# A change to a kernel

A Trainium2 kernel in raw Bass. Each change is traced through the code before it is run; then its result is given, and at the end why.

## The inputs

From the reference program:

~~~python
kernel_name = 'mk_metaformer_d2_conv_nchw128_r4_d44d09'
~~~

The reference program's inputs, by name, type and shape:

~~~text
x: float32 [8, 32, 24, 24]
L0_conv_W_trans: float32 [96, 32]
L0_ffn_gate_w: float32 [16, 32]
L0_ffn_gate_b: float32 [16]
L0_ffn_weight1: float32 [16, 33, 128]
L0_ffn_weight2: float32 [16, 129, 32]
L1_conv_Wconv: float32 [32, 32]
L1_conv_bconv: float32 [32]
L1_conv_Wa: float32 [81, 81]
L1_conv_ba: float32 [81]
L1_conv_Wb: float32 [81, 81]
L1_conv_bb: float32 [81]
L1_conv_Wc: float32 [81, 81]
L1_conv_bc: float32 [81]
L1_ffn_ffn_w1: float32 [33, 19, 32, 128]
L1_ffn_ffn_b1: float32 [33, 19, 128]
L1_ffn_ffn_w2: float32 [33, 19, 128, 32]
L1_ffn_ffn_b2: float32 [33, 19, 32]
L1_ffn_wq: float32 [33, 19, 32, 32]
L1_ffn_wk: float32 [33, 19, 32, 32]
L1_ffn_wv: float32 [33, 19, 32, 32]
L1_ffn_wo: float32 [33, 19, 32, 32]
L1_ffn_attn_mask: bool [33, 19]
L1_ffn_ffn_mask: bool [33, 19]
~~~

## The kernel

This version passes the check below. Parts that the changes do not touch are left out, as marked.

~~~python
from contextlib import ExitStack
import concourse.bass as bass
import numpy as np
from concourse import mybir
B, C, HH, WW = 8, 32, 24, 24
S = HH * WW
P = 128
TB = P // C
T = B // TB
HS = S // 2
HEADS, HD, NBR = 4, C // 4, 9
PW = WW + 2
QS = S // 4
TRI = 3
E_, H1, K_ = 16, 128, 8
SC_, NCH = 96, S // 96
FULL, TAIL = S // P, S % P
R, NP = 9, 3
R2, NPT = R * R, NP * NP
RV = HH // NP
V2 = RV * RV
BAND = NP * V2
GRP = P // NPT
NGRP = -(-B * C // GRP)
GW = GRP * NPT
ALL = NGRP - 1
END = B * C - ALL * GRP
GW_END = END * NPT
GV, GV_END = GW + V2, GW_END + V2
NB_, NOPS = 33, 19
MWORDS = -(-NB_ * NOPS // 4)
NONE = 4 * 1000
INV = 1.0 / R
_COLS = [("idn", P), ("cen", P), ("mean", T * 32), ("heads", T * P), ("hsum", T * 32), ("own", B), ("blk", GV), ("blk_end", GV_END),
# ... lines 35 to 39 left out
NCST = _o
# ... lines 41 to 43 left out
    def put(name, a):
        t[:a.shape[0], OFF[name][0]:OFF[name][0] + a.shape[1]] = a
# ... lines 46 to 72 left out
def row_table():
    return 4 * np.arange(NB_ * NOPS, dtype=np.float32)[None, :]
def metaformer(nc, x, L0_conv_W_trans, L0_ffn_gate_w, L0_ffn_gate_b, L0_ffn_weight1, L0_ffn_weight2,
# ... lines 76 to 79 left out
    ALU, ACT, AX = mybir.AluOpType, mybir.ActivationFunctionType, mybir.AxisListType
    ctx = ExitStack()
    with ctx:
        def sb(name, shape, dt=f32):
            return ctx.enter_context(nc.sbuf_tensor(name, shape, dt))
        def sem(name):
            return ctx.enter_context(nc.semaphore(name))
        cst = sb("cst", [P, NCST])
        def con(name, rows=P, first=0):
            return cst[first:first + rows, OFF[name][0]:OFF[name][1]]
        idn = con("idn")
# ... lines 91 to 106 left out
        conv_bd = sb("conv_bd", [P, P])
# ... lines 108 to 129 left out
        ew2_sum = sb("ew2_sum", [P, E_])
        eb2_sum = sb("eb2_sum", [E_, 1])
        hid_x = sb("hid_x", [H1, E_, 32])
        eout_bd = sb("eout_bd", [P, 2, B, C])
        wa = sb("wa", [R2, V2 + 1])
        wb = sb("wb", [R2, V2 + 1])
        wc = sb("wc", [R2, V2 + 1])
        wcT = sb("wcT", [P, V2])
        mab = sb("mab", [P, P])
        bc_rows = sb("bc_rows", [V2, B * C])
        xT = sb("xT", [P, B * C * NPT])
        uT = prods[:, 0, 0:7, :].rearrange("k n s -> k (n s)")
        gram = sb("gram", [GW, NGRP, GV])
        yvT = prods[0:V2, 1, 4:8, :].rearrange("k n s -> k (n s)")
        h = sb("h", [P, T, S])
        x3b = sb("x3b", [P, T, S])
        fw1 = sb("fw1", [P, H1])
        fw2 = sb("fw2", [H1, C])
        fb1 = sb("fb1", [H1, 1])
# ... lines 149 to 160 left out
        both = sb("both", [1, NB_ * NOPS])
# ... lines 162 to 187 left out
        PS = ctx.enter_context(nc.psum_tensor("PS", [P, 8, 512], f32))
        x_ld = [sem(f"x_ld{i}") for i in range(3)]
        c0_in, c1_in, c2_in, gb_ld, w_ld, wconv_ld, ew_ld, mask_ld, out_st = (
            sem(n) for n in ("c0_in", "c1_in", "c2_in", "gb_ld", "w_ld", "wconv_ld", "ew_ld", "mask_ld", "out_st"))
# ... lines 192 to 212 left out
        pT_done, xT_rdy, u_done, u_rdy, gram_done, gram_rdy, cval_rdy, yv_done, yv_rdy, back_done = (
            sem(n) for n in ("pT_done", "xT_rdy", "u_done", "u_rdy", "gram_done", "gram_rdy", "cval_rdy", "yv_done",
                             "yv_rdy", "back_done"))
        late_rdy, next_rdy, h_upd, row_done, ctl_step, ctrl_rdy, fw_ld, aw_ld = (
            sem(n) for n in ("late_rdy", "next_rdy", "h_upd", "row_done", "ctl_step", "ctrl_rdy", "fw_ld", "aw_ld"))
        fw1_ld, fb1_ld, fb2_ld, x3b_rdy, fw_free, z_done, fin_rdy = (
            sem(n) for n in ("fw1_ld", "fb1_ld", "fb2_ld", "x3b_rdy", "fw_free", "z_done", "fin_rdy"))
        f1_done, relu_act, relu_dve, tok1_done, tok_relu, tok_done, tok_rdy, pool_steps = (
            sem(n) for n in ("f1_done", "relu_act", "relu_dve", "tok1_done", "tok_relu", "tok_done", "tok_rdy",
                             "pool_steps"))
        wc_rep = sem("wc_rep")
        waited, wide_first = sem("waited"), sem("wide_first")
        at_pe, at_dve, at_act = (sem(n) for n in ("at_pe", "at_dve", "at_act"))
        def half(t, first=0, step=2):
            return PS[:, first + step * t:first + step * t + 2, 0:HS]
        def quarters(a, t):
            return a[:, t, 0:S].rearrange("p (q s) -> p q s", q=4)
        def wide(i, t):
            if i == 3:
                return PS[:, VB[i] + 2 * t:VB[i] + 2 * t + 2, 0:HS].rearrange("p b (q s) -> p b q s", q=2)
            return PS[:, VB[i]:VB[i] + 4, t * QS:(t + 1) * QS]
        def wide_out(i, t, q):
            if i == 3:
                return PS[:, VB[i] + 2 * t + q // 2, (q % 2) * QS:(q % 2 + 1) * QS]
            return PS[:, VB[i] + q, t * QS:(t + 1) * QS]
        def wide_of(i, a, t):
            if i == 3:
                return a[:, t, 0:S].rearrange("p (b q s) -> p b q s", b=2, q=2)
            return quarters(a, t)
        def band_of(t, q):
            return cst[32 * q:32 * q + 32, OFF["heads"][0] + P * t:OFF["heads"][0] + P * (t + 1)]
        XB, VB = ((0, 2), (2, 0), (0, 6), (0, 2)), (4, 4, 2, 4)
        def cut(a, t):
            return a[:, t, 0:S].rearrange("p (g s) -> p g s", g=2)
        def patches(a, i):
            return a.rearrange("p (r i c j) -> p i j r c", r=RV, i=NP, c=RV)[:, i, :, :, :]
        def band(first, i):
            return PS[:, first + i // 2, (i % 2) * BAND:(i % 2 + 1) * BAND].rearrange("p (j r c) -> p j r c", j=NP, r=RV)
        def piece(i, t, g):
            if i != 2:
                return PS[:, XB[i][t] + g, 0:HS], slice(g * HS, (g + 1) * HS)
            return PS[:, XB[i][t] + g, 0:(2 - g) * BAND], slice(2 * g * BAND, (2 + g) * BAND)
        def rows24(a):
            return a.rearrange("p g (r c) -> p g r c", c=WW)
        def inner(a, t):
            return a[:, t, 1:1 + HH, 1:1 + WW].rearrange("p (g r) c -> p g r c", g=2)
        QKV = [(0, 0, 0), (1, 0, 2), (0, 1, 4), (1, 1, 6), (2, 0, 0), (2, 1, 4)]
        Q_BANK = 0
        SCORE = (2, 3, 6)
        WT, WG = HS, HS + 96
        RING = ((0, 1), (4, 5), (6, 7))
        SUM_BANK = 7
        NDVE = 6
        GROUPS = T * NBR // TRI
        def ring(p):
            return RING[p % len(RING)]
        def taps(a, t, q, dy):
            v = a[:, t, 6 * q + dy:6 * q + dy + 6, 0:WW]
            return bass.AP(v.tensor, v.offset, [v.ap[0], [1, TRI], [PW, 6], [1, WW]])
        QUADS = [(g, min(4, NGRP - g)) for g in range(0, NGRP, 4)]
        GRAM_BANK = [2, 4, 6, 2, 4]
        YV_BANK = [0, 1, 6, 7, 2]
        BACK_BANK = [0, 4]
        PICK_BANK = (7, 2)
        PROB_BANK = 2
        HID_BANK, EOUT_BANK = 4, 5
        SLOT = (0, 4)
        Z_BANK = (0, 6)
        WIDE_ORDER = ([(t, q) for t in range(T) for q in range(4)],
                      [(0, 0), (0, 2), (1, 1), (1, 3), (0, 1), (0, 3), (1, 0), (1, 2)])
        TOK = (4, 0)
        NHALF = 2 * T
        PAIRS = -(-NPT // 2)
        APE_I, ADVE_I, AACT_I = 3, 7, 1
        APE_B, ADVE_B, AACT_B = 2 + NCH * APE_I, 3 + NCH * ADVE_I, NCH * AACT_I
        FW_DMAS = 16 * 2
        ADVE_R = 1 + B * ADVE_B
        def pool_src(j, e):
            a = PS[j * C:(j + 1) * C, 3, e * B + j:e * B + j + 1]
            return bass.AP(a.tensor, a.offset, [a.ap[0], [TB * B, TB], [P + TB, T]])
        def pool_dst(j, e):
            a = pool_bd[e * C:(e + 1) * C, :, :].rearrange("c g (e t b) -> c e b g t", e=TB, t=T)
            return a[:, e, j, :, :]
        def gate_cols(j):
            a = gate_bd[j * C:(j + 1) * C, 0, j:j + 1]
            return bass.AP(a.tensor, a.offset, [a.ap[0], [P + TB, T], [B, E_]])
        def hid_cells():
            a = hid_x[:, 0, 0:B]
            return bass.AP(a.tensor, a.offset, [a.ap[0], [TB * 32, TB], [32 + B, TB], [1, B]])
        def flat2(a):
            return a.rearrange("p (g s) -> p g s", g=2)
        x_sem = (None, x1_rdy, x2_rdy, x3_rdy)
        y_sem = (y_rdy, y_rdy, y_rdy, h_upd)
        def pair(i):
            return min(2, NPT - 2 * i)
        def runs(a, i):
            return a[:, 0:ALL * GW].rearrange("k (g q) -> k g q", q=GW)[:, :, 2 * i * GRP:(2 * i + pair(i)) * GRP]
        def u_runs(i):
            return uT[:, 0:ALL * GV].rearrange("k (g q) -> k g q", q=GV)[:, :, 2 * i * GRP:(2 * i + pair(i)) * GRP]
        def u_tail(i):
            return uT[:, ALL * GV + 2 * i * END:ALL * GV + (2 * i + pair(i)) * END]
        def gram_cells(k, n):
            return PS[0:GW, GRAM_BANK[k]:GRAM_BANK[k] + n // 2, 0:2 * GV].rearrange("p b (g c) -> p b g c", g=2)
        def by_patch(a, i):
            return a[:, 0:ALL * GW].rearrange("k (g p j) -> k p g j", g=ALL, p=NPT)[:, 2 * i:2 * i + pair(i), :, :]
        def tail(a, i):
            return a[:, ALL * GW + 2 * i * END:ALL * GW + (2 * i + pair(i)) * END]
        def gw_of(g):
            return GW if g < NGRP - 1 else GW_END
        def wait_for(eng, signal, value):
            eng.wait_ge(signal, value)
            if not isinstance(value, int):
                eng.sem_inc(waited, 1)
        def band_add(vec, t, i):
            px = slice(i * BAND, (i + 1) * BAND)
            return vec.tensor_tensor(patches(y[:, t, :], i), xs[3][:, t, px].rearrange("p (j r c) -> p j r c", j=NP, r=RV),
                                     h[:, t, px].rearrange("p (j r c) -> p j r c", j=NP, r=RV), ALU.add)
        def final_add(vec, t):
            for i in range(NP):
                last = band_add(vec, t, i)
            last.then_inc(fin_rdy, 1)
        block = ctx.enter_context(nc.Block())
        @block.sync
        def _(sp):
# ... lines 337 to 342 left out
            sp.dma_start(cst[:, OFF["hsum"][0]:], consts[:, OFF["hsum"][0]:]).then_inc(c2_in, 16)
            sp.dma_start(gb[:, :], L0_ffn_gate_b.rearrange("(e o) -> e o", o=1).to_broadcast([E_, B]).unsqueeze(2)).then_inc(gb_ld, 16)
            sp.dma_start(mask32[0:1, 0, :], L1_ffn_attn_mask).then_inc(mask_ld, 16)
            sp.dma_start(mask32[0:1, 1, :], L1_ffn_ffn_mask).then_inc(mask_ld, 16)
            sp.dma_start(rowc[:, :], row_codes).then_inc(mask_ld, 16)
            for i, (w, b) in enumerate(((L1_conv_Wa, L1_conv_ba), (L1_conv_Wb, L1_conv_bb), (L1_conv_Wc, L1_conv_bc))):
                dst = (wa, wb, wc)[i]
                sp.dma_start(dst[:, 0:V2].rearrange("o (r c) -> o r c", r=RV),
                             w.rearrange("o (r c) -> o r c", r=R)[:, 0:RV, 0:RV]).then_inc(wconv_ld, 16)
                sp.dma_start(dst[:, V2:V2 + 1], b.rearrange("(p o) -> p o", o=1)).then_inc(wconv_ld, 16)
            sp.dma_start(bc_rows[:, :].rearrange("k (b c) -> k b c", c=C),
                         L1_conv_bconv.partition_broadcast(V2).unsqueeze(1).to_broadcast([V2, B, C])).then_inc(wconv_ld, 16)
            for e in range(TB):
                sp.dma_start(ew1[e * C:(e + 1) * C, :, :],
                             L0_ffn_weight1[e::TB, 0:C, :].rearrange("g c h -> c g h")).then_inc(ew_ld, 16)
            sp.dma_start(eb1[:, :], L0_ffn_weight1[:, C, :]).then_inc(ew_ld, 16)
            sp.dma_start(ew2[:, :, 0, :], L0_ffn_weight2[:, 0:H1, :].rearrange("e h c -> h e c")).then_inc(ew_ld, 16)
            sp.dma_start(eb2[:, 0, :], L0_ffn_weight2[:, H1, :]).then_inc(ew_ld, 16)
            steps, cr, row_no = (sp.alloc_register(n) for n in ("sp_steps", "sp_code", "sp_row"))
            sp.reg_mov(steps, 0)
            sp.wait_ge(border0, 1)
            sp.wait_ge(ctrl_rdy, 1)
            sp.reg_load(cr, ctrl[0:1, 0:1])
            with sp.While(lambda: sp.snap(cr) < NONE):
# ... lines 367 to 369 left out
                def of_step(w):
                    if len(w.shape) == 4:
                        return w.rearrange("b o c d -> (b o) c d")[bass.ds(rw, 1), :, :].rearrange("o c d -> (o c) d")
                    return w.rearrange("b o c -> (b o) c")[bass.ds(rw, 1), :].rearrange("o c -> c o")
# ... lines 374 to 376 left out
                with sp.If((c_ & 1) > 0):
                    wait_for(sp, fw_free, sp.snap(steps, min_val=0, max_val=NB_) + 1)
                    sp.dma_start(fw1[:, :],
                                 of_step(L1_ffn_ffn_w1).unsqueeze(0).to_broadcast([TB, C, H1])).then_inc(fw1_ld, 16)
                    sp.dma_start(fb1[:, :], of_step(L1_ffn_ffn_b1)).then_inc(fb1_ld, 16)
                    sp.dma_start(fw2[:, :], of_step(L1_ffn_ffn_w2)).then_inc(fw_ld, 16)
                    sp.dma_start(fb2_row[:, :], of_step(L1_ffn_ffn_b2).rearrange("c o -> o c")).then_inc(fw_ld, 16)
                    sp.dma_start(fb2[:, :], of_step(L1_ffn_ffn_b2).unsqueeze(0).to_broadcast([TB, C, 1])).then_inc(fb2_ld, 16)
                sp.reg_add(steps, steps, 1)
                wait_for(sp, ctrl_rdy, sp.snap(steps) + 1)
# ... lines 387 to 393 left out
        def _(pool):
# ... lines 395 to 399 left out
            nc.gpsimd.memset(gate_bd[:, :, :], 0.0)
            nc.gpsimd.memset(conv_bd[:, :], 0.0).then_inc(bd_zero, 1)
            nc.gpsimd.memset(kpad[:, :, :, :], 0.0)
            nc.gpsimd.memset(pool_bd[:, :, :], 0.0)
# ... lines 404 to 409 left out
            pool.wait_ge(xT_ones, 1)
            nc.gpsimd.memset(xT[V2:P, :], 0.0).then_inc(xT_ones, 1)
            pool.wait_ge(xT_ones, 2)
            nc.gpsimd.memset(xT[V2:V2 + 1, :], 1.0).then_inc(xT_ones, 1)
            pool.wait_ge(xT_ones, 3)
            for t in range(T):
# ... lines 416 to 426 left out
            def tap(n):
                return prods[:, n // NBR, n % NBR, :]
            def into(a, b):
                return nc.gpsimd.tensor_tensor(tap(a), tap(a), tap(b), ALU.add).then_inc(padd_rdy, 1)
            pool.wait_ge(tap_rdy, 4)
            into(0, 1)
# ... lines 433 to 449 left out
            for t, parts, full in ((0, (0, 2, 3, 6, 8), x1_half), (1, (9, 12, 14, 15), x1_rdy)):
                total = xs[1][:, t, :]
                nc.gpsimd.tensor_tensor(total, x_in[:, t, :], tap(parts[0]), ALU.add).then_inc(x1_part, 1)
                for n in parts[1:]:
                    done += 1
# ... lines 455 to 457 left out
            def x2_sum():
                pool.wait_ge(x1_half, 1)
                pool.wait_ge(x1_rdy, 1)
                for t in range(T):
                    pool.wait_ge(scat_copied, t + 1)
                    for i in range(NP):
                        px = xs[2][:, t, i * BAND:(i + 1) * BAND].rearrange("p (j r c) -> p j r c", j=NP, r=RV)
                        last = nc.gpsimd.tensor_tensor(px, px, patches(xs[1][:, t, :], i), ALU.add)
                    last.then_inc(x2_rdy, 1)
# ... lines 467 to 490 left out
        def _(pe):
            def keep_clock(n, bank, width=HS):
                for i in range(n):
                    nc.tensor.matmul(PS[:, bank, 0:width], sq[:, 0, 0:P], sq[:, 0, 0:width], start=True, stop=True)
            def centre(i, src, t):
                for g in range(2):
                    pe.wait_ge(*((x_ld[(g, 2)[t]], 16) if i == 0 else (x_sem[i], t + 1)))
                    nc.tensor.matmul(PS[:, XB[i][t] + g, 0:HS], con("cen"), cut(src, t)[:, g, :],
                                     start=True, stop=True).then_inc(xc_rdy, 1)
            def variances(i):
                mean = con("mean").rearrange("p (t m) -> p t m", t=T)
                for t in range(T):
                    for q in range(4):
                        if q % 2 == 0:
                            pe.wait_ge(sq_rdy, 2 * (T * i + t) + q // 2 + 1)
                        last = nc.tensor.matmul(PS[32 * q:32 * q + 32, VB[i], 0:QS], mean[:, t, :], sq[:, t, q * QS:(q + 1) * QS],
                                                start=(t == 0), stop=(t == T - 1), skip_group_check=True)
                last.then_inc(var_rdy, 1)
                if i != 2:
                    keep_clock(2, VB[i] + 1)
                    keep_clock(1, VB[i] + 1, 96)
# ... lines 512 to 524 left out
            def layernorm(i, src):
                for t in range(T):
                    centre(i, src, t)
                variances(i)
                widen(i)
# ... lines 530 to 542 left out
            def qkv_product(i):
                w, t, bank = QKV[i]
                pe.wait_ge(y_rdy, t + 1)
                if i == 0:
                    pe.wait_ge(wT_copied, 2)
                if i == 1:
                    pe.wait_ge(xc_copied, T)
                if i >= 4:
                    pe.wait_ge(prod_rdy, NDVE * (i - 3))
                for g in range(2):
                    last = nc.tensor.matmul(PS[:, bank + g, 0:HS], qkv_bd[:, w, :], cut(y, t)[:, g, :], start=True, stop=True)
                last.then_inc(qkv_done, 1)
# ... lines 555 to 580 left out
            def sums(m):
                pe.wait_ge(sexp_rdy, m + 1)
                for n in range(m * TRI, (m + 1) * TRI):
                    last = nc.tensor.matmul(PS[:, SUM_BANK, 0:QS], idn, att[:, n, :], start=(n == 0), stop=(n == NBR - 1),
                                            skip_group_check=True)
                if m == NBR // TRI - 1:
                    last.then_inc(ssum_rdy, 1)
            def add_in(t, src, first=False, last=False):
                for g in range(2):
                    done = nc.tensor.matmul(PS[:, XB[1][t] + g, 0:HS], con("cen"), src[:, g * HS:(g + 1) * HS],
                                            start=first, stop=last, skip_group_check=True)
                    if last:
                        done.then_inc(xc_rdy, 1)
            def add_tap(n, last=False):
                add_in(n // NBR, prods[:, n // NBR, n % NBR, :], last=last)
            def spreads(g):
                t, m = divmod(g, NBR // TRI)
                pe.wait_ge(*((norm_dve, 1) if m == 0 else (norm_pool, m)))
                for h in range(2):
                    if g >= 2 or g + h == 2:
                        pe.wait_ge(tap_rdy, 4 * g - 2)
                    for q in (2 * h, 2 * h + 1):
                        last = nc.tensor.matmul(PS[:, ring(2 * g + h)[q % 2], 0:TRI * QS], band_of(t, q),
                                                attn[32 * q:32 * q + 32, m * TRI:(m + 1) * TRI, :], start=True, stop=True)
                    last.then_inc(spread_rdy, 1)
# ... lines 606 to 639 left out
            def preload(t):
                for i in range(NP):
                    nc.tensor.matmul(band(XB[2][t], i), idn, patches(xc[:, t, :], i), start=(i % 2 == 0), stop=False,
                                     skip_group_check=True)
# ... lines 644 to 678 left out
            def scatter(t, kind):
                for i in range(NP):
                    last = nc.tensor.matmul(band(XB[2][t], i), eout_bd[:, kind, TB * t:TB * (t + 1), :].rearrange("p b c -> p (b c)"),
                                            patches(pick, i), start=(kind == 0), stop=True, skip_group_check=True)
                    if kind == 1 and i > 0:
                        last.then_inc(xc_rdy, 1)
                if kind == 0:
                    last.then_inc(scat_done, 1)
# ... lines 687 to 713 left out
            scatter(0, 0)
            widen(2)
            pe.wait_ge(xc_copied, 2 * T + 2)
            scatter(1, 0)
            def pixels_out(i):
                if i < T:
                    pe.wait_ge(scat_copied, i + 1)
                for t in range(T):
                    pe.wait_ge(y_rdy, 2 * T + t + 1)
                    for p in range(2 * i, min(2 * i + 2, NPT)):
                        last = nc.tensor.matmul(PS[0:V2, i, ((p % 2) * T + t) * P:((p % 2) * T + t + 1) * P],
                                                y[:, t, p * V2:(p + 1) * V2], conv_bd[:, :],
                                                start=True, stop=True, skip_group_check=True)
                last.then_inc(pT_done, 1)
            def mab_product(i):
                pe.wait_ge(xT_rdy, i + 1)
                n, bank = pair(i) * GRP * ALL, (5 + i) % 8
                nc.tensor.matmul(PS[:, bank, 0:n], mab[:, :], runs(xT, i), start=True, stop=True)
                nc.tensor.matmul(PS[:, bank, n:n + pair(i) * END], mab[:, :], tail(xT, i), start=True, stop=True).then_inc(u_done, 1)
            pixels_out(0)
            for i in range(1, PAIRS):
                pixels_out(i)
                mab_product(i - 1)
            mab_product(PAIRS - 1)
            def gram_products(k, part=slice(0, GV)):
                g0, n = QUADS[k]
                for i in range(n):
                    w = gw_of(g0 + i)
                    cols = slice((g0 + i) * GW, (g0 + i) * GW + w)
                    lo, hi = part.start, min(part.stop, w + V2)
                    last = nc.tensor.matmul(PS[0:w, GRAM_BANK[k] + i // 2, (i % 2) * GV + lo:(i % 2) * GV + hi], xT[:, cols],
                                            uT[:, (g0 + i) * GV + lo:(g0 + i) * GV + hi], start=True, stop=True,
                                            skip_group_check=True)
                if lo == 0:
                    last.then_inc(gram_done, 1)
            def yv_quad(k):
                g0, n = QUADS[k]
                pe.wait_ge(gram_rdy, k + 1)
                for i in range(n):
                    w = gw_of(g0 + i)
                    last = nc.tensor.matmul(PS[0:V2, YV_BANK[k], i * GW:i * GW + w], gram[0:w, g0 + i, w:w + V2],
                                            gram[0:w, g0 + i, 0:w], start=True, stop=True)
                last.then_inc(yv_done, 1)
            pe.wait_ge(wc_rep, 1)
            gram_products(0, slice(GW, GV))
            pe.wait_ge(u_rdy, PAIRS)
            gram_products(0, slice(0, GW))
            for k in (1, 2):
                gram_products(k)
            yv_quad(0)
            gram_products(3)
            yv_quad(1)
            gram_products(4)
            for k in (2, 3, 4):
                yv_quad(k)
            keep_clock(1, 5)
            pe.wait_ge(yv_rdy, 5)
            yv3 = yvT[:, :].rearrange("k (p b) -> k p b", p=NPT)
            for t in range(T):
                for p in range(NPT):
                    last = nc.tensor.transpose(PS[:, BACK_BANK[t] + p // 6, (p % 6) * V2:(p % 6 + 1) * V2],
                                               yv3[:, p, t * P:(t + 1) * P], idn[0:V2, 0:V2])
                last.then_inc(back_done, 1)
            def first_token(h_, bank):
                nc.tensor.transpose(PS[0:1, bank, 0:C], h_[0:C, 0, 0:1], idn[0:C, 0:C]).then_inc(row_done, 1)
            pe.wait_ge(x3_rdy, 1)
            first_token(xs[3], 6)
            for t in range(T):
                centre(3, xs[3], t)
            variances(3)
            pe.wait_ge(ctl_step, 2)
            cr = pe.alloc_register("pe_code")
            pe.wait_ge(ctrl_rdy, 1)
# ... lines 787 to 803 left out
            def second(t, nf):
                wait_for(pe, relu_act, nf * NHALF + 3 + t)
                wait_for(pe, relu_dve, nf * NHALF + 2 + 2 * t)
                for i in range(NP):
                    for j in range(TB):
                        last = nc.tensor.matmul(PS[j * C:(j + 1) * C, Z_BANK[t] + i // 2, (i % 2) * BAND:(i % 2 + 1) * BAND], fw2[:, :],
                                                relu_h[:, t * TB + j, i * BAND:(i + 1) * BAND], start=True, stop=True,
                                                skip_group_check=True)
                    if i > 0:
                        last.then_inc(z_done, 1)
# ... lines 814 to 818 left out
            with pe.While(lambda: pe.snap(cr) < NONE):
# ... lines 820 to 853 left out
                with pe.If((c_ & 1) > 0):
# ... lines 855 to 858 left out
                    wait_for(pe, h_upd, na * T + nf * T + 1)
                    nc.tensor.matmul(PS[:, bank, col:col + 1], fw1[0:C, :], h[0:C, 0, 0:1], start=True, stop=True).then_inc(tok1_done, 1)
                    hidden(0, na, nf)
                    wait_for(pe, fw_ld, nf * FW_DMAS + FW_DMAS)
                    wait_for(pe, tok_relu, nf + 1)
                    nc.tensor.matmul(PS[0:1, bank, col:col + C], tok_h[:, :], fw2[:, :], start=True, stop=False)
                    nc.tensor.matmul(PS[0:1, bank, col:col + C], one[:, :], fb2_row[:, :], start=False, stop=True).then_inc(tok_done, 1)
                    for k in range(1, NHALF):
                        hidden(k, na, nf)
# ... lines 868 to 880 left out
        def _(act):
            act.dma_start(cst[:, 0:OFF["mean"][0]], consts[:, 0:OFF["mean"][0]]).then_inc(c0_in, 16)
            act.dma_start(x_in[:, 1, :], x[TB:B].rearrange("b c h w -> (b c) (h w)")).then_inc(x_ld[2], 16)
            def layernorm(i, eps):
                def squares(t):
                    for g in range(2):
                        act.wait_ge(xc_rdy, 2 * (T * i + t) + g + 1)
                        src, px = piece(i, t, g)
                        nc.scalar.activation(sq[:, t, px], src, ACT.Square).then_inc(sq_rdy, 1)
                def keep(t):
                    if i != 2:
                        last = nc.scalar.copy(cut(xc, t), half(0, XB[i][t]))
                    else:
                        for g in range(2):
                            src, px = piece(i, t, g)
                            last = nc.scalar.copy(xc[:, t, px], src)
                    last.then_inc(xc_copied, 1)
                squares(0)
                keep(0)
                squares(1)
                act.wait_ge(var_rdy, i + 1)
                nc.scalar.activation(std[:, :], PS[:, VB[i], 0:QS], ACT.Sqrt, bias=eps[:, :]).then_inc(std_rdy, 1)
                keep(1)
            def load_table(f):
                nc.scalar.activation(tab[:, :], tab[:, :], f)
# ... lines 906 to 910 left out
            def qkv_out(i):
                w, t, bank = QKV[i]
                act.wait_ge(qkv_done, i + 1)
                src = PS[:, bank:bank + 2, 0:HS]
                if w == 0:
                    nc.scalar.copy(cut(q_sb, t), src).then_inc(qkv_rdy, 1)
                else:
                    nc.scalar.copy(inner((kpad, vpad)[w - 1], t), rows24(src)).then_inc(qkv_rdy, 1)
            for i in range(5):
                qkv_out(i)
# ... lines 921 to 943 left out
            for c in range(0, FULL + 1, 2):
                act.wait_ge(yT_done, c // 2 + 1)
                n, w = (2, P) if c < FULL else (1, TAIL)
                nc.scalar.copy(yT[0:w, c:c + n, :, :].rearrange("k c t p -> k (c t p)"), PS[0:w, 4 + c // 2, 0:n * T * P]).then_inc(yT_rdy, 1)
            load_table(ACT.Gelu)
            act.wait_ge(x1_half, 1)
            act.wait_ge(x1_rdy, 1)
            act.wait_ge(mab_copied, 1)
            nc.scalar.copy(uT[:, 0:ALL * GV].rearrange("k (g q) -> k g q", q=GV)[:, :, GW:GV],
                           wcT[:, :].unsqueeze(1).to_broadcast([P, ALL, V2]))
            nc.scalar.copy(uT[:, ALL * GV + GW_END:ALL * GV + GV_END], wcT[:, :]).then_inc(wc_rep, 1)
            act.wait_ge(pool_done, 1)
            act.wait_ge(border0, 1)
# ... lines 957 to 966 left out
                for g in range(2):
                    src, px = piece(2, t, g)
                    last = nc.scalar.copy(xs[2][:, t, px], src)
                last.then_inc(scat_copied, 1)
            act.wait_ge(x1_half, 1)
            act.wait_ge(x1_rdy, 1)
            for i in range(PAIRS):
                act.wait_ge(u_done, i + 1)
                n, bank = pair(i) * GRP * ALL, (5 + i) % 8
                nc.scalar.copy(u_runs(i), PS[:, bank, 0:n].rearrange("k (g q) -> k g q", g=ALL))
                nc.scalar.copy(u_tail(i), PS[:, bank, n:n + pair(i) * END]).then_inc(u_rdy, 1)
            def yv_copy(k):
                g0, n = QUADS[k]
                act.wait_ge(yv_done, k + 1)
                full = n if g0 + n < NGRP else n - 1
                yv4 = yvT[:, :].rearrange("k (p b) -> k p b", p=NPT)
                last = nc.scalar.copy(yv4[:, :, g0 * GRP:(g0 + full) * GRP].rearrange("k p (g j) -> k g p j", j=GRP),
                                      PS[0:V2, YV_BANK[k], 0:full * GW].rearrange("k (g p j) -> k g p j", g=full, p=NPT))
                if full < n:
                    last = nc.scalar.copy(yv4[:, :, ALL * GRP:], PS[0:V2, YV_BANK[k], full * GW:full * GW + GW_END]
                                          .rearrange("k (p j) -> k p j", p=NPT))
                last.then_inc(yv_rdy, 1)
            for k in range(5):
                yv_copy(k)
            layernorm(3, eps5)
            runs_a, runs_f, steps, cr = (act.alloc_register(n) for n in ("act_a", "act_f", "act_steps", "act_code"))
            for r in (runs_a, runs_f, steps):
                act.reg_mov(r, 0)
            act.wait_ge(ctrl_rdy, 1)
            act.reg_load(cr, ctrl[0:1, 0:1])
            with act.While(lambda: act.snap(cr) < NONE):
# ... lines 998 to 1006 left out
                with act.If((c_ & 1) > 0):
# ... lines 1008 to 1011 left out
                    wait_for(act, tok1_done, nf + 1)
                    nc.scalar.activation(tok_h[:, :], PS[:, bank, col:col + 1], ACT.Relu, bias=fb1[:, :]).then_inc(tok_relu, 1)
                    wait_for(act, tok_done, nf + 1)
                    nc.scalar.copy(token[:, :], PS[0:1, bank, col:col + C]).then_inc(tok_rdy, 1)
                    for k in range(NHALF):
                        t, g = divmod(k, 2)
# ... lines 1018 to 1033 left out
        def _(dve):
# ... lines 1035 to 1040 left out
            def layernorm(i, dst, between=None):
                dve.wait_ge(std_rdy, i + 1)
                nc.vector.reciprocal(rstd[:, :], std[:, :]).then_inc(rstd_rdy, 1)
                if i == 0:
                    for j in range(TB):
                        rows = slice(j * C, (j + 1) * C)
                        nc.vector.tensor_copy(gate_cols(j), PS[0:C, 0, WG:WG + E_].unsqueeze(1).to_broadcast([C, T, E_]))
                        last = nc.vector.tensor_copy(conv_bd[rows, j * C:(j + 1) * C], PS[0:C, 0, WG + E_:WG + E_ + C])
                    last.then_inc(wT_copied, 1)
                if between:
                    between()
                dve.wait_ge(rwide_rdy, i + 1)
                for t in range(T):
                    dve.wait_ge(xc_copied, T * i + t + 1)
                    nc.vector.tensor_tensor(wide_of(i, dst, t), wide(i, t), wide_of(i, xc, t), ALU.mult).then_inc(y_sem[i], 1)
# ... lines 1056 to 1074 left out
            for m in range(NBR // TRI):
                nc.vector.tensor_tensor(att[:, m * TRI:(m + 1) * TRI, :], PS[:, SCORE[m], 0:TRI * QS].rearrange("p (m s) -> p m s", s=QS),
                                        smax[:, :].unsqueeze(1).to_broadcast(part), ALU.subtract).then_inc(sdiff_rdy, 1)
            dve.wait_ge(ssum_rdy, 1)
            nc.vector.reciprocal(srec[:, :], PS[:, SUM_BANK, 0:QS]).then_inc(srec_rdy, 1)
# ... lines 1080 to 1093 left out
            dve.wait_ge(tap_rdy, 4 * GROUPS)
            nc.vector.tensor_tensor(prods[:, 1, 5, :], prods[:, 1, 5, :], prods[:, 1, 8, :], ALU.add).then_inc(vadd_rdy, 1)
            layernorm(1, y)
            dve.wait_ge(logit_rdy, 2)
# ... lines 1098 to 1113 left out
            for w, total, rows in ((ew2[:, :, :, :], ew2_sum, P), (eb2[:, :, :].unsqueeze(1), eb2_sum, E_)):
                nc.vector.tensor_reduce(total[:, :], w[:, :, 0, :], AX.X, ALU.add).then_inc(ewc_sum, 1)
            dve.wait_ge(ewc_sum, 2)
            for w, total, rows in ((ew2[:, :, :, :], ew2_sum, P), (eb2[:, :, :].unsqueeze(1), eb2_sum, E_)):
                nc.vector.scalar_tensor_tensor(w[:, :, 1, :], total[:, :].unsqueeze(2).to_broadcast([rows, total.shape[1], C]), -1.0 / C,
                                               w[:, :, 0, :], ALU.mult, ALU.add).then_inc(ewc_rdy, 1)
            dve.wait_ge(border0, 1)
            dve.wait_ge(pool_done, 1)
# ... lines 1122 to 1124 left out
            last.then_inc(pool_dve, 1)
            dve.wait_ge(eo_done, 1)
            for kind in (1, 0):
                nc.vector.scalar_tensor_tensor(eout_bd[:, kind, :, :],
                                               PS[:, EOUT_BANK, kind * C:(kind + 1) * C].unsqueeze(1).to_broadcast([P, B, C]), prec[:, :],
                                               con("own").unsqueeze(2).to_broadcast([P, B, C]), ALU.mult, ALU.mult).then_inc(eobd_rdy, 1)
            layernorm(2, y)
            dve.wait_ge(wconv_ld, 16 * 7)
            dve.wait_ge(xT_ones, 3)
            for i in range(5):
                dve.wait_ge(pT_done, i + 1)
                n = pair(i)
                cells = PS[0:V2, i, 0:n * B * C].rearrange("k (p b) -> k p b", p=n)
                nc.vector.tensor_tensor(by_patch(xT[0:V2, :], i), cells[:, :, 0:ALL * GRP].rearrange("k p (g j) -> k p g j", j=GRP),
                                        bc_rows[:, 0:ALL * GRP].rearrange("k (g j) -> k g j", j=GRP).unsqueeze(1)
                                        .to_broadcast([V2, n, ALL, GRP]), ALU.add)
                nc.vector.tensor_tensor(tail(xT[0:V2, :], i).rearrange("k (p j) -> k p j", p=n), cells[:, :, ALL * GRP:],
                                        bc_rows[:, ALL * GRP:].unsqueeze(1).to_broadcast([V2, n, END]), ALU.add).then_inc(xT_rdy, 1)
            for k, (g0, n) in enumerate(QUADS):
                dve.wait_ge(gram_done, k + 1)
                full = n if g0 + n < NGRP else n - 1
                last = nc.vector.tensor_tensor(gram[:, g0:g0 + full, :].rearrange("p (b g) c -> p b g c", g=2), gram_cells(k, full),
                                               con("blk", GW).unsqueeze(1).unsqueeze(1).to_broadcast([GW, full // 2, 2, GV]), ALU.mult)
                if full < n:
                    last = nc.vector.tensor_tensor(gram[0:GW_END, NGRP - 1, 0:GV_END],
                                                   PS[0:GW_END, GRAM_BANK[k] + 1, 0:GV_END],
                                                   con("blk_end", GW_END), ALU.mult)
# ... lines 1152 to 1163 left out
            CTL = 6
            def choose(n, token, after=()):
                base = n * CTL
                after = dict(after)
                def between(k):
                    if k in after:
                        after[k]()
# ... lines 1171 to 1183 left out
                wait_for(dve, ctl_step, base + 5)
                nc.vector.tensor_reduce(cand[:, :], csel[:, :, :], AX.X, ALU.add).then_inc(ctl_step, 1)
                wait_for(dve, ctl_step, base + 6)
                nc.vector.tensor_reduce(ctrl[:, 0:1], cand[:, :], AX.X, ALU.min).then_inc(ctrl_rdy, 1)
                nc.vector.tensor_reduce(nextf[:, :], cand[:, :], AX.X, ALU.min).then_inc(next_rdy, 1)
            def strike_out(n):
                wait_for(dve, next_rdy, n + 1)
                nc.vector.tensor_scalar(late[:, :], con("istep", 1), nextf[:, :], float(NONE), ALU.is_le, ALU.mult).then_inc(late_rdy, 1)
                wait_for(dve, late_rdy, 2 * n + 1)
                nc.vector.tensor_tensor(code[:, :, :], code[:, :, :], late[:, :].unsqueeze(2).to_broadcast([1, NB_, NOPS]),
                                        ALU.add).then_inc(late_rdy, 1)
                wait_for(dve, late_rdy, 2 * n + 2)
            dve.sem_inc(fw_free, 1)
# ... lines 1197 to 1201 left out
            def relu(k, nf):
                t, g = divmod(k, 2)
                wait_for(dve, f1_done, nf * NHALF + k + 1)
                nc.vector.tensor_scalar(relu_h[:, t * TB + 2:t * TB + 4, g * HS:(g + 1) * HS], half(0, SLOT[k % 2] + 2),
                                        fb1[:, :], 0.0, ALU.add, ALU.max).then_inc(relu_dve, 1)
            def result(t, nf):
                wait_for(dve, x3b_rdy, nf * T + t + 1)
                for i in range(NP):
                    wait_for(dve, z_done, 2 * (nf * T + t) + (1, 1, 2)[i])
                    px = slice(i * BAND, (i + 1) * BAND)
                    last = nc.vector.tensor_tensor(patches(y[:, t, :], i), band(Z_BANK[t], i),
                                                   x3b[:, t, px].rearrange("p (j r c) -> p j r c", j=NP, r=RV), ALU.add)
                last.then_inc(fin_rdy, 1)
            with dve.While(lambda: dve.snap(cr) < NONE):
                c_ = dve.snap(cr, min_val=0, max_val=4 * NB_ * NOPS - 1)
                with dve.If((c_ & 2) > 0):
# ... lines 1218 to 1222 left out
                    with dve.Fori(0, B) as b:
                        d0 = na * ADVE_R + 1 + b * ADVE_B
                        p0 = na * (B * APE_B) + b * APE_B
                        wait_for(dve, at_dve, d0)
                        nc.vector.tensor_copy(hb[:, :], h0[:, bass.ds(b, 1), :].rearrange("c b s -> c (b s)")).then_inc(at_dve, 1)
                        wait_for(dve, at_pe, p0 + 1)
                        nc.vector.tensor_copy(qT_[:, :].rearrange("p (g s) -> p g s", g=2), PS[0:C, 0:2, 0:HS])
                        nc.vector.tensor_copy(kT_[:, :].rearrange("p (g s) -> p g s", g=2), PS[0:C, 2:4, 0:HS])
                        nc.vector.tensor_copy(vk[:, :, :].rearrange("k c d -> k (c d)"), PS[0:SC_, 4, 0:NCH * C]).then_inc(at_dve, 1)
                        with dve.Fori(0, NCH) as i:
                            di = d0 + 2 + i * ADVE_I
                            pi = p0 + 1 + i * APE_I
                            wait_for(dve, at_dve, di)
                            nc.vector.tensor_copy(qi[:, :], qT_[:, bass.ds(i * SC_, SC_)]).then_inc(at_dve, 1)
                            wait_for(dve, at_pe, pi + 1)
                            nc.vector.tensor_reduce(nmax[:, 0:1], PS[0:SC_, 0:2, 0:HS], AX.XY, ALU.max, negate=True).then_inc(at_dve, 1)
# ... lines 1239 to 1281 left out
def kernel(**inputs):
# ... lines 1283 to 1286 left out
    for name, a in inputs.items():
# ... lines 1288 to 1293 left out
        args[name] = nc.dram_tensor("in_" + name, a.shape, mybir.dt.from_np(a.dtype), kind="ExternalInput").ap()
    arrays["consts"] = constant_table()
    args["consts"] = nc.dram_tensor("consts", (P, NCST), mybir.dt.float32, kind="ExternalInput").ap()
    arrays["row_codes"] = row_table()
    args["row_codes"] = nc.dram_tensor("row_codes", (1, NB_ * NOPS), mybir.dt.float32, kind="ExternalInput").ap()
    args["out"] = nc.dram_tensor("result", (B, C, HH, WW), mybir.dt.float32, kind="ExternalOutput").ap()
# ... lines 1300 to 1302 left out
~~~

## The check

Each version is built for the chip and then run in the instruction-level simulator with its race detector on. The run must end, and the outputs must be finite and agree with the reference within bounds. A version can fail by a data race, a semaphore race, a deadlock, NaN or inf, wrong values, a read of memory that it has not written, or a refusal by the build. The simulator fills memory that was never written with NaN and refuses most reads of bytes that still belong to an earlier tile. The race detector takes semaphore waits and drains, with what follows from them, as order. Queue order serves between TensorE's matmuls and transposes, except in the row-tile case below; on another engine it does not order a compute instruction's write after an earlier compute instruction's read, whatever the distance. It also counts as data races, when nothing orders them, two engines on one PSUM bank and 32-partition quadrant, reads included; two matmuls from different row tiles of one tiling mode into one bank and quadrant; and two Pool instructions in which different Q7 cores both read or both write the same 16 partitions, the cores being counted from each operand's start partition. A wait on an engine's compute instruction covers its earlier compute instructions. Most reads of SBUF or PSUM bytes last written under another tensor's name are refused, padding included.

## Change 1, to the kernel above

~~~diff
--- before.py
+++ after.py
@@ -136,7 +136,7 @@
         wc = sb("wc", [R2, V2 + 1])
         wcT = sb("wcT", [P, V2])
         mab = sb("mab", [P, P])
-        bc_rows = sb("bc_rows", [V2, B * C])
+        bc_rows = sb("bc_rows", [P, B * C])
         xT = sb("xT", [P, B * C * NPT])
         uT = prods[:, 0, 0:7, :].rearrange("k n s -> k (n s)")
         gram = sb("gram", [GW, NGRP, GV])
@@ -221,6 +221,7 @@
             sem(n) for n in ("f1_done", "relu_act", "relu_dve", "tok1_done", "tok_relu", "tok_done", "tok_rdy",
                              "pool_steps"))
         wc_rep = sem("wc_rep")
+        tail_rdy = sem("tail_rdy")
         waited, wide_first = sem("waited"), sem("wide_first")
         at_pe, at_dve, at_act = (sem(n) for n in ("at_pe", "at_dve", "at_act"))
         def half(t, first=0, step=2):
@@ -309,14 +310,10 @@
             return a[:, 0:ALL * GW].rearrange("k (g q) -> k g q", q=GW)[:, :, 2 * i * GRP:(2 * i + pair(i)) * GRP]
         def u_runs(i):
             return uT[:, 0:ALL * GV].rearrange("k (g q) -> k g q", q=GV)[:, :, 2 * i * GRP:(2 * i + pair(i)) * GRP]
-        def u_tail(i):
-            return uT[:, ALL * GV + 2 * i * END:ALL * GV + (2 * i + pair(i)) * END]
         def gram_cells(k, n):
             return PS[0:GW, GRAM_BANK[k]:GRAM_BANK[k] + n // 2, 0:2 * GV].rearrange("p b (g c) -> p b g c", g=2)
         def by_patch(a, i):
             return a[:, 0:ALL * GW].rearrange("k (g p j) -> k p g j", g=ALL, p=NPT)[:, 2 * i:2 * i + pair(i), :, :]
-        def tail(a, i):
-            return a[:, ALL * GW + 2 * i * END:ALL * GW + (2 * i + pair(i)) * END]
         def gw_of(g):
             return GW if g < NGRP - 1 else GW_END
         def wait_for(eng, signal, value):
@@ -351,7 +348,7 @@
                              w.rearrange("o (r c) -> o r c", r=R)[:, 0:RV, 0:RV]).then_inc(wconv_ld, 16)
                 sp.dma_start(dst[:, V2:V2 + 1], b.rearrange("(p o) -> p o", o=1)).then_inc(wconv_ld, 16)
             sp.dma_start(bc_rows[:, :].rearrange("k (b c) -> k b c", c=C),
-                         L1_conv_bconv.partition_broadcast(V2).unsqueeze(1).to_broadcast([V2, B, C])).then_inc(wconv_ld, 16)
+                         L1_conv_bconv.partition_broadcast(P).unsqueeze(1).to_broadcast([P, B, C])).then_inc(wconv_ld, 16)
             for e in range(TB):
                 sp.dma_start(ew1[e * C:(e + 1) * C, :, :],
                              L0_ffn_weight1[e::TB, 0:C, :].rearrange("g c h -> c g h")).then_inc(ew_ld, 16)
@@ -720,16 +717,19 @@
                     pe.wait_ge(scat_copied, i + 1)
                 for t in range(T):
                     pe.wait_ge(y_rdy, 2 * T + t + 1)
-                    for p in range(2 * i, min(2 * i + 2, NPT)):
-                        last = nc.tensor.matmul(PS[0:V2, i, ((p % 2) * T + t) * P:((p % 2) * T + t + 1) * P],
-                                                y[:, t, p * V2:(p + 1) * V2], conv_bd[:, :],
+                    for k in range(pair(i)):
+                        p = 2 * i + k
+                        last = nc.tensor.matmul(PS[V2 * k:V2 * (k + 1), i, t * P:(t + 1) * P], y[:, t, p * V2:(p + 1) * V2], conv_bd[:, :],
                                                 start=True, stop=True, skip_group_check=True)
                 last.then_inc(pT_done, 1)
             def mab_product(i):
                 pe.wait_ge(xT_rdy, i + 1)
                 n, bank = pair(i) * GRP * ALL, (5 + i) % 8
-                nc.tensor.matmul(PS[:, bank, 0:n], mab[:, :], runs(xT, i), start=True, stop=True)
-                nc.tensor.matmul(PS[:, bank, n:n + pair(i) * END], mab[:, :], tail(xT, i), start=True, stop=True).then_inc(u_done, 1)
+                last = nc.tensor.matmul(PS[:, bank, 0:n], mab[:, :], runs(xT, i), start=True, stop=True)
+                if i == PAIRS - 1:
+                    pe.wait_ge(tail_rdy, PAIRS)
+                    last = nc.tensor.matmul(PS[:, bank, n:n + GW_END], mab[:, :], xT[:, ALL * GW:], start=True, stop=True)
+                last.then_inc(u_done, 1)
             pixels_out(0)
             for i in range(1, PAIRS):
                 pixels_out(i)
@@ -751,8 +751,8 @@
                 pe.wait_ge(gram_rdy, k + 1)
                 for i in range(n):
                     w = gw_of(g0 + i)
-                    last = nc.tensor.matmul(PS[0:V2, YV_BANK[k], i * GW:i * GW + w], gram[0:w, g0 + i, w:w + V2],
-                                            gram[0:w, g0 + i, 0:w], start=True, stop=True)
+                    last = nc.tensor.matmul(PS[V2 * (i % 2):V2 * (i % 2 + 1), YV_BANK[k], i // 2 * GW:i // 2 * GW + w], gram[0:w, g0 + i, w:w + V2],
+                                            gram[0:w, g0 + i, 0:w], start=True, stop=True, skip_group_check=True)
                 last.then_inc(yv_done, 1)
             pe.wait_ge(wc_rep, 1)
             gram_products(0, slice(GW, GV))
@@ -764,16 +764,20 @@
             gram_products(3)
             yv_quad(1)
             gram_products(4)
-            for k in (2, 3, 4):
-                yv_quad(k)
-            keep_clock(1, 5)
-            pe.wait_ge(yv_rdy, 5)
             yv3 = yvT[:, :].rearrange("k (p b) -> k p b", p=NPT)
-            for t in range(T):
+            def turn_back(t):
                 for p in range(NPT):
                     last = nc.tensor.transpose(PS[:, BACK_BANK[t] + p // 6, (p % 6) * V2:(p % 6 + 1) * V2],
                                                yv3[:, p, t * P:(t + 1) * P], idn[0:V2, 0:V2])
                 last.then_inc(back_done, 1)
+            yv_quad(2)
+            yv_quad(3)
+            pe.wait_ge(yv_rdy, 3)
+            turn_back(0)
+            yv_quad(4)
+            keep_clock(1, 5)
+            pe.wait_ge(yv_rdy, 5)
+            turn_back(1)
             def first_token(h_, bank):
                 nc.tensor.transpose(PS[0:1, bank, 0:C], h_[0:C, 0, 0:1], idn[0:C, 0:C]).then_inc(row_done, 1)
             pe.wait_ge(x3_rdy, 1)
@@ -973,18 +977,24 @@
             for i in range(PAIRS):
                 act.wait_ge(u_done, i + 1)
                 n, bank = pair(i) * GRP * ALL, (5 + i) % 8
-                nc.scalar.copy(u_runs(i), PS[:, bank, 0:n].rearrange("k (g q) -> k g q", g=ALL))
-                nc.scalar.copy(u_tail(i), PS[:, bank, n:n + pair(i) * END]).then_inc(u_rdy, 1)
+                last = nc.scalar.copy(u_runs(i), PS[:, bank, 0:n].rearrange("k (g q) -> k g q", g=ALL))
+                if i == PAIRS - 1:
+                    last = nc.scalar.copy(uT[:, ALL * GV:ALL * GV + GW_END], PS[:, bank, n:n + GW_END])
+                last.then_inc(u_rdy, 1)
+            def by_group(first, n):
+                a = yvT[:, first:first + GRP]
+                return bass.AP(a.tensor, a.offset, [a.ap[0], [2 * GRP, n], [B * C, NPT], [1, GRP]])
             def yv_copy(k):
                 g0, n = QUADS[k]
                 act.wait_ge(yv_done, k + 1)
                 full = n if g0 + n < NGRP else n - 1
                 yv4 = yvT[:, :].rearrange("k (p b) -> k p b", p=NPT)
-                last = nc.scalar.copy(yv4[:, :, g0 * GRP:(g0 + full) * GRP].rearrange("k p (g j) -> k g p j", j=GRP),
-                                      PS[0:V2, YV_BANK[k], 0:full * GW].rearrange("k (g p j) -> k g p j", g=full, p=NPT))
+                for r in range(2):
+                    first = (g0 + r) * GRP
+                    last = nc.scalar.copy(by_group(first, full // 2), PS[V2 * r:V2 * (r + 1), YV_BANK[k], 0:full // 2 * GW]
+                                          .rearrange("k (g p j) -> k g p j", g=full // 2, p=NPT))
                 if full < n:
-                    last = nc.scalar.copy(yv4[:, :, ALL * GRP:], PS[0:V2, YV_BANK[k], full * GW:full * GW + GW_END]
-                                          .rearrange("k (p j) -> k p j", p=NPT))
+                    last = nc.scalar.copy(yv4[:, :, ALL * GRP:], PS[0:V2, YV_BANK[k], GW:GW + GW_END].rearrange("k (p j) -> k p j", p=NPT))
                 last.then_inc(yv_rdy, 1)
             for k in range(5):
                 yv_copy(k)
@@ -1131,15 +1141,19 @@
             layernorm(2, y)
             dve.wait_ge(wconv_ld, 16 * 7)
             dve.wait_ge(xT_ones, 3)
-            for i in range(5):
+            for i in range(PAIRS):
                 dve.wait_ge(pT_done, i + 1)
-                n = pair(i)
-                cells = PS[0:V2, i, 0:n * B * C].rearrange("k (p b) -> k p b", p=n)
-                nc.vector.tensor_tensor(by_patch(xT[0:V2, :], i), cells[:, :, 0:ALL * GRP].rearrange("k p (g j) -> k p g j", j=GRP),
-                                        bc_rows[:, 0:ALL * GRP].rearrange("k (g j) -> k g j", j=GRP).unsqueeze(1)
-                                        .to_broadcast([V2, n, ALL, GRP]), ALU.add)
-                nc.vector.tensor_tensor(tail(xT[0:V2, :], i).rearrange("k (p j) -> k p j", p=n), cells[:, :, ALL * GRP:],
-                                        bc_rows[:, ALL * GRP:].unsqueeze(1).to_broadcast([V2, n, END]), ALU.add).then_inc(xT_rdy, 1)
+                for k in range(pair(i)):
+                    rows = slice(V2 * k, V2 * (k + 1))
+                    last = nc.vector.tensor_tensor(by_patch(xT[0:V2, :], i)[:, k, :, :],
+                                                   PS[rows, i, 0:ALL * GRP].rearrange("k (g j) -> k g j", j=GRP),
+                                                   bc_rows[rows, 0:ALL * GRP].rearrange("k (g j) -> k g j", j=GRP), ALU.add)
+                last.then_inc(xT_rdy, 1)
+                for k in range(pair(i)):
+                    p, rows = 2 * i + k, slice(V2 * k, V2 * (k + 1))
+                    last = nc.vector.tensor_tensor(xT[0:V2, ALL * GW + p * END:ALL * GW + (p + 1) * END], PS[rows, i, ALL * GRP:B * C],
+                                                   bc_rows[rows, ALL * GRP:], ALU.add)
+                last.then_inc(tail_rdy, 1)
             for k, (g0, n) in enumerate(QUADS):
                 dve.wait_ge(gram_done, k + 1)
                 full = n if g0 + n < NGRP else n - 1
~~~

### Trace

1. Hunks in order.
 - `bc_rows` grows from 64 to 128 partitions, same bytes per partition.
 - New semaphore `tail_rdy`.
 - Helpers `u_tail` and `tail` go.
 - The bias DMA broadcasts to P rows.
 - `pixels_out` puts the second patch of a pair on partitions 64:128, columns t*128, banks 0..3.
 - `mab_product` does the tail once, at i=4, after `tail_rdy` 5.
 - `yv_quad` alternates partitions 0:64 and 64:128, columns i//2*GW.
 - Transposes become `turn_back(t)`; `turn_back(0)` moves before `yv_quad(4)`, with a wait on `yv_rdy` 3.
 - ACT: one u tail copy of 36 columns, and `by_group` in `yv_copy`.
 - DVE: per-patch adds, `xT_rdy` after the runs, `tail_rdy` after the tails.

2. Constants: V2=64, GRP=14, NGRP=19, GW=126, ALL=18, END=4, GW_END=36, GV=190, GV_END=100, PAIRS=5. QUADS sizes are 4,4,4,4,3.

3. `pixels_out`, i=0: k=0 writes PS[0:64, 0, t*128..], k=1 writes PS[64:128, 0, ...]. Contraction is 128 and output is 64 partitions starting at 0 or 64, so the Trainium skill's rule that the output's start partition (0/32/64/96) is the column tile is met. Nothing accumulates, so `start=True` clearing written bits loses nothing: it clears bits and not data. At i=4, pair=1, only rows 0:64 are written and DVE reads only k=0.

4. Are the newly written upper halves of banks 0..3 still being read? Banks 0 and 1 belonged to the layer-2 piece t=0, which ACT copies over all 128 partitions; `scat_copied` 1 is awaited first. Banks 2..4 held `wide(2,t)`, read by DVE over all partitions. `pixels_out(0)` has already waited `y_rdy` 6 for t=1, before any write to bank 2. Closed by those waits.

5. DVE adds, i=0, k=1: inputs PS[64:128, 0, 0:252] and `bc_rows[64:128, 0:252]`, output xT[0:64]. There is one PSUM input and one SBUF input, both starting at 64, so the two-SBUF-quadrant hazard does not arise. Output in another quadrant is the form `gate_cols(j)` already uses from PS[0:C]. Shapes: `by_patch(...)[:, k]` is [64,18,14], PS gives [64,18,14], and the bias the same. `bc_rows` rows 64:128 are filled by the seventh `wconv_ld` DMA, and DVE waits 16*7. Tail columns 2268+p*4 match the old p-major order.

6. Now `xT_rdy` rises before the tail reads of bank i. Can PE overwrite that bank meanwhile? `mab_product` banks are 5,6,7,0,1. Bank 0 is written at i=3 after `xT_rdy` 4, and bank 1 at i=4 after `xT_rdy` 5. The waited DVE instruction covers its earlier ones, so the tails of i=0 and i=1 are done. The DVE tail of i=4 reads bank 4 while PE writes bank 1: different banks. Gram writes to banks 2..5 follow `pe.wait_ge(tail_rdy, PAIRS)`, so tails 2, 3 and 4 are finished. Closed.

7. SBUF side: `runs(xT, i)` reads columns under 2268 while DVE writes tails at 2268 and up. They are disjoint. At i=4, `xT[:, ALL*GW:]` is 36 columns, all written by tails p=0..8 (`tail_rdy` 5). Rows 64:128 come from Pool, and DVE waited `xT_ones` 3. PSUM columns 252:288 fit in the bank. `u_done` rides the last matmul, and matmuls complete in program order.

8. ACT, i=0..3: `u_runs` only, 504 columns or fewer. At i=4 uT[3420:3456] receives 36 columns; `wc_rep` filled 3456:3520. Together that is GV_END=100 for group 18. `gram_products(4)` follows `u_rdy` 5, so all bytes are present. ACT reads banks 5,6,7,0,1 while DVE tails read bank i. Bank 0 under ACT needs `u_done` 4, which is past the DVE read of bank 0; bank 1 closes likewise.

9. `yv_quad`, k=0: i=0 goes to rows 0:64 columns 0:126; i=1 to rows 64:128 columns 0:126; i=2 to rows 0:64 columns 126:252; i=3 to rows 64:128 columns 126:252. At k=4: groups 16 and 17 take columns 0:126 in each half, and group 18 takes rows 0:64 columns 126:162. Contractions 126 and 36 both start at row 0, so two different row tiles of one mode never appear.

10. Upper halves of YV banks 0,1,6,7,2: banks 0 and 1 were last read by the u copies (`u_rdy` 5). Banks 6 and 7 were read in gram k=2 (`gram_rdy` 3 or later). Bank 2 was read in gram k=3, and `yv_quad(4)` waits `gram_rdy` 5. Closed.

11. `by_group(first, n)` uses steps 28, 256 and 1 with counts n, 9, 14. For r=0, k=0 the columns begin at 0 and 28, groups 0 and 2; for r=1 at 14 and 42, groups 1 and 3. The source rows 64*r have blocks (i//2) in the same order. At k=4, n=1: groups 16 and 17 at 224 and 238. The remainder reads PS[0:64, 2, 126:162] into columns 252:256 of each patch. All three free dims match, and the highest index is 2303, inside 2304.

12. `turn_back(0)` reads yv3 columns 0:128 of each patch. Group 9 covers 126:140, so groups 0..9 are needed. Quads 0..2 cover groups 0..11, columns 0:168, and `pe.wait_ge(yv_rdy, 3)` guarantees them. `yv_copy(3)` writes 168:224 and `yv_copy(4)` 224:256: interleaved per patch but byte-disjoint. Would an interleaved footprint be flagged? `runs(xT, i)` beside the DVE's `by_patch` i+1 interleaves the same way in the passing code.

13. Its banks are 0 and 1 (p//6). ACT's reads of YV banks 0 and 1 precede `yv_rdy` 2. Concurrent ACT reads touch bank 7, DVE gram reads banks 2..5. `keep_clock(1, 5)` and `turn_back(1)` on banks 4,5 come after `gram_rdy` 5 in `yv_quad(4)`. `turn_back(1)` needs columns 128:256 and waits `yv_rdy` 5.

14. Could the new wait deadlock? `yv_rdy` 3 needs `yv_done` 3, issued earlier on PE, and `yv_quad(3)` needs `gram_rdy` 4, whose product was issued earlier. Gram k=4 is also issued before the wait. No cycle.

15. The consumer of `back_done` is in the left-out DVE lines. It now may start t=0 with `yv_quad(4)` and `yv_copy(4)` in flight. By its banks 0 and 1 it meets neither bank 2 nor 4,5. `centre(3, ...)` to bank 2 comes after `yv_rdy` 5. The aliasing of `xs[3]` is not printed, so that small uncertainty stays.

16. Forecast: no fault traced. The riskiest new access is `turn_back(0)` reading yvT and writing banks 0,1 early, closed by `pe.wait_ge(yv_rdy, 3)`; next is the delayed tail read of bank i, closed by `xT_rdy` order and `tail_rdy` 5. The version should pass.

Verdict before the run: it passes the check (chance of passing: 88 in 100).

### Result

The version passed the check. It also gave the right result on a Trainium2 chip.

## Why change 1 passed

A near version failed with a data race:

~~~text
PsumBankConflict: PSUM bank conflict (core 0): PE WRITE(PS) and the earlier DVE READ(PS) both use PSUM bank 0, partitions 64-95, and nothing orders them: the earlier instruction is DVE instruction #97 and engine PE is only synchronized with DVE instructions through #96.
Prior Instruction I-1498 : DVE TensorTensor out=[dt.float32@xT_set+2272:[[2304, 64], [8, 4], [1, 4]]] in=[dt.float32@PS_set+262396:[[4096, 64], [512, 4], [1, 4]], dt.float32@bc_rows_set+16636:[[256, 64], [0, 4], [1, 4]]] op=AluOpType.add  update:S[tail_rdy]++1
[cut]
~~~

From that version to this one:

~~~diff
--- before.py
+++ after.py
@@ -315,8 +315,4 @@
         def by_patch(a, i):
             return a[:, 0:ALL * GW].rearrange("k (g p j) -> k p g j", g=ALL, p=NPT)[:, 2 * i:2 * i + pair(i), :, :]
-        def tails(k):
-            n = PAIRS - k
-            a = xT[0:V2, ALL * GW + k * END:ALL * GW + (k + 1) * END]
-            return bass.AP(a.tensor, a.offset, [a.ap[0], [2 * END, n], [1, END]])
         def gw_of(g):
             return GW if g < NGRP - 1 else GW_END
@@ -732,5 +728,5 @@
                 last = nc.tensor.matmul(PS[:, bank, 0:n], mab[:, :], runs(xT, i), start=True, stop=True)
                 if i == PAIRS - 1:
-                    pe.wait_ge(tail_rdy, 2)
+                    pe.wait_ge(tail_rdy, PAIRS)
                     last = nc.tensor.matmul(PS[:, bank, n:n + GW_END], mab[:, :], xT[:, ALL * GW:], start=True, stop=True)
                 last.then_inc(u_done, 1)
@@ -1146,9 +1142,4 @@
             dve.wait_ge(wconv_ld, 16 * 7)
             dve.wait_ge(xT_ones, 3)
-            def last_pairs(k):
-                n = PAIRS - k
-                nc.vector.tensor_tensor(tails(k), PS[V2 * k:V2 * (k + 1), 0:n, ALL * GRP:B * C],
-                                        bc_rows[V2 * k:V2 * (k + 1), ALL * GRP:].unsqueeze(1).to_broadcast([V2, n, END]),
-                                        ALU.add).then_inc(tail_rdy, 1)
             for i in range(PAIRS):
                 dve.wait_ge(pT_done, i + 1)
@@ -1159,6 +1150,9 @@
                                                    bc_rows[rows, 0:ALL * GRP].rearrange("k (g j) -> k g j", j=GRP), ALU.add)
                 last.then_inc(xT_rdy, 1)
-                if i >= PAIRS - 2:
-                    last_pairs(PAIRS - 1 - i)
+                for k in range(pair(i)):
+                    p, rows = 2 * i + k, slice(V2 * k, V2 * (k + 1))
+                    last = nc.vector.tensor_tensor(xT[0:V2, ALL * GW + p * END:ALL * GW + (p + 1) * END], PS[rows, i, ALL * GRP:B * C],
+                                                   bc_rows[rows, ALL * GRP:], ALU.add)
+                last.then_inc(tail_rdy, 1)
             for k, (g0, n) in enumerate(QUADS):
                 dve.wait_ge(gram_done, k + 1)
~~~

The delayed tail reads were the likeliest place to break. `xT_rdy` now rises after the run adds only, and `mab_product(i)` writes bank `(5 + i) % 8`: bank 0 at i=3, after `xT_rdy` 4, and bank 1 at i=4, after `xT_rdy` 5. Here each tail add reads `PS[rows, i, ALL * GRP:B * C]`, one bank, before the next trip's adds. The tails of banks 0 and 1 therefore precede the awaited instructions, and by the stated check a wait on an engine's compute instruction covers its earlier compute instructions. Tail 3 comes after `xT_rdy` 4 and tail 4 after `xT_rdy` 5, but they read banks 3 and 4.

The near version kept the tails back: at i=3, just after the fourth `xT_rdy`, `last_pairs(1)` read `0:n` with n=4, banks 0 to 3 on partitions 64 to 127. The message fits: output 2272 = 18*126+4, PS offset 262396 = 64*4096+252, four steps of 512. DVE #97 is that read; PE was synchronised only through #96, the last run add. The PE write is likely `mab_product(3)` in bank 0; its instruction is cut. Its columns 0:504 cover 252:256, so values were at risk too (not run).

The rule comes from the message and the Trainium skill's PSUM page: two engines on one bank and quadrant need an order.

The trace in hindsight. The forecast was right. Step 6 decided it: it asked whether PE could overwrite a bank before the late tail read, and closed it by DVE order, `xT_rdy` 4 and 5, and different banks for the last tails.

Step 13 has one false part: "DVE gram reads banks 2..5". At `turn_back(0)`, `yv_quad(3)` has already waited for `gram_rdy` 4, so only gram k=4 can remain, in banks 4 and 5. The conclusion stands.

Step 15 rested on left-out lines for the `back_done` consumer and `xs[3]`; the pass settles that doubt for the simulator's check. Step 12's doubt about interleaved but disjoint columns is settled there too.

To carry over. When a ready signal is moved ahead of a later read of the same PSUM banks, list for each remaining read its banks and check that the other engine's next write to each waits on that read itself or on a compute instruction or drain its engine issued after it.
